# Running the whole first layer before attention: one scan, gate and depthwise path for all images, and a single 256-query attention path with its starting loads and call order

A Trainium2 kernel in Tile, reviewed for correctness before it was run.

## The reference

~~~python
import numpy as np
import jax
import jax.numpy as jnp
def _softmax(x, axis=-1):
    return jax.nn.softmax(x, axis=axis)
def _gelu(x):
    return jax.nn.gelu(x, approximate=True)
def _silu(x):
    return jax.nn.silu(x)
def _sigmoid(x):
    return jax.nn.sigmoid(x)
def _layernorm(x, axis=-1, eps=1e-5):
    m = jnp.mean(x, axis=axis, keepdims=True)
    v = jnp.var(x, axis=axis, keepdims=True)
    return (x - m) / jnp.sqrt(v + eps)
def _scatter_add(tgt, idx, src, axis=0):
    return tgt.at[idx].add(src)
def _segment_sum(src, seg, n):
    return jax.ops.segment_sum(src, seg, n)
kernel_name = 'mk_conv_seq_d2_conv_nhwc256_87b617'
def setup_inputs(seed: int = 0):
    np.random.seed(seed)
    _w = jnp.asarray
    def _rec_inputs():
        import jax
        import jax.numpy as jnp
        _gk = jax.random.key(seed)
        x = -0.0002928 + 1 * jax.random.normal(jax.random.fold_in(_gk, 1), (4, 64, 64, 256), jnp.float32)
        return x
    x = _rec_inputs()
    def _L0_conv_setup():
        import jax, jax.numpy as jnp
        import numpy as np
        import math
        DIM = 256
        INNER = 384
        DSTATE = 8
        DTRANK = 48
        WS = 2
        B, H, W = (4, 64, 64)
        EPS = 1e-05
        def _layernorm(x, g, b):
            mu = jnp.mean(x, axis=-1, keepdims=True)
            var = jnp.mean(jnp.square(x - mu), axis=-1, keepdims=True)
            return (x - mu) * jax.lax.rsqrt(var + EPS) * g + b
        def _window_partition(x, ws):
            b, h, w, c = x.shape
            x = x.reshape(b, h // ws, ws, w // ws, ws, c).transpose(0, 1, 3, 2, 4, 5)
            return x.reshape(-1, ws * ws, c)
        def _window_unpartition(x, ws, h, w, b):
            c = x.shape[-1]
            x = x.reshape(b, h // ws, w // ws, ws, ws, c).transpose(0, 1, 3, 2, 4, 5)
            return x.reshape(b, h, w, c)
        def _light_s6(x, xproj_W, dt_W, dt_b, A_log, D):
            proj = x @ xproj_W
            dt_raw = proj[..., :DTRANK]
            b_st = proj[..., DTRANK:DTRANK + DSTATE]
            c_st = proj[..., DTRANK + DSTATE:]
            dt = jax.nn.silu(dt_raw @ dt_W + dt_b)
            a = -jnp.exp(A_log)
            dA = jnp.exp(dt[..., None] * a)
            dBx = dt[..., None] * b_st[:, :, None, :] * x[..., None]
            def step(state, inp):
                dA_t, dBx_t, c_t = inp
                state = dA_t * state + dBx_t
                y = jnp.einsum('bcn,bn->bc', state, c_t)
                return (state, y)
            state0 = jnp.zeros((x.shape[0], x.shape[2], DSTATE), x.dtype)
            _, ys = jax.lax.scan(step, state0, (dA.transpose(1, 0, 2, 3), dBx.transpose(1, 0, 2, 3), c_st.transpose(1, 0, 2)))
            y = ys.transpose(1, 0, 2)
            return y + x * D
        key = jax.random.key(seed)
        ks = jax.random.split(key, 16)
        s = 0.02
        a = jnp.tile(jnp.arange(1, DSTATE + 1, dtype=jnp.float32)[None, :], (INNER, 1))
        A_log = jnp.log(a)
        dt_bias = jnp.full((INNER,), math.log(math.expm1(0.1)), dtype=jnp.float32)
        return {'x': jax.random.normal(ks[0], (B, H, W, DIM), jnp.float32), 'norm_g': jnp.ones((DIM,), jnp.float32), 'norm_b': jnp.zeros((DIM,), jnp.float32), 'in_proj_W': jax.random.normal(ks[1], (DIM, 2 * INNER), jnp.float32) * s, 'fwd_xproj_W': jax.random.normal(ks[2], (INNER, DTRANK + 2 * DSTATE), jnp.float32) * s, 'fwd_dt_W': jax.random.normal(ks[3], (DTRANK, INNER), jnp.float32) * s, 'fwd_dt_b': dt_bias, 'fwd_A_log': A_log, 'fwd_D': jnp.ones((INNER,), jnp.float32), 'bwd_xproj_W': jax.random.normal(ks[4], (INNER, DTRANK + 2 * DSTATE), jnp.float32) * s, 'bwd_dt_W': jax.random.normal(ks[5], (DTRANK, INNER), jnp.float32) * s, 'bwd_dt_b': dt_bias, 'bwd_A_log': A_log, 'bwd_D': jnp.ones((INNER,), jnp.float32), 'dw_kernel': jax.random.normal(ks[6], (3, 3, 1, INNER), jnp.float32) * s, 'pw_W': jax.random.normal(ks[7], (INNER, INNER), jnp.float32) * s, 'gate': jnp.zeros((INNER,), jnp.float32), 'out_W': jax.random.normal(ks[8], (INNER, DIM), jnp.float32) * s, 'norm2_g': jnp.ones((DIM,), jnp.float32), 'norm2_b': jnp.zeros((DIM,), jnp.float32), 'fuse_W1': jax.random.normal(ks[9], (DIM, 2 * DIM), jnp.float32) * s, 'fuse_b1': jnp.zeros((2 * DIM,), jnp.float32), 'fuse_W2': jax.random.normal(ks[10], (2 * DIM, DIM), jnp.float32) * s, 'fuse_b2': jnp.zeros((DIM,), jnp.float32)}
    _L0_conv_all = _L0_conv_setup()
    _L0_conv_in = {k: v for k, v in _L0_conv_all.items() if k in ('norm_g', 'norm_b', 'in_proj_W', 'fwd_xproj_W', 'fwd_dt_W', 'fwd_dt_b', 'fwd_A_log', 'fwd_D', 'bwd_xproj_W', 'bwd_dt_W', 'bwd_dt_b', 'bwd_A_log', 'bwd_D', 'dw_kernel', 'pw_W', 'gate', 'out_W', 'norm2_g', 'norm2_b', 'fuse_W1', 'fuse_b1', 'fuse_W2', 'fuse_b2', )}
    del _L0_conv_all
    def _L1_conv_setup():
        import jax, jax.numpy as jnp
        import numpy as np
        B, H, W, C = (8, 64, 64, 256)
        CK = C // 8
        key = jax.random.key(seed)
        ks = jax.random.split(key, 10)
        s = lambda fan_in: 1.0 / np.sqrt(fan_in)
        return {'x': jax.random.normal(ks[0], (B, H, W, C), dtype=jnp.float32), 'Wf': jax.random.normal(ks[1], (C, CK), dtype=jnp.float32) * s(C), 'bf': jnp.zeros((CK,), dtype=jnp.float32), 'Wg': jax.random.normal(ks[2], (C, CK), dtype=jnp.float32) * s(C), 'bg': jnp.zeros((CK,), dtype=jnp.float32), 'Wh': jax.random.normal(ks[3], (C, C), dtype=jnp.float32) * s(C), 'bh': jnp.zeros((C,), dtype=jnp.float32), 'Wo': jax.random.normal(ks[4], (C, C), dtype=jnp.float32) * s(C), 'bo': jnp.zeros((C,), dtype=jnp.float32), 'gamma': jax.random.normal(ks[5], (1,), dtype=jnp.float32)}
    _L1_conv_all = _L1_conv_setup()
    _L1_conv_in = {k: v for k, v in _L1_conv_all.items() if k in ('Wf', 'bf', 'Wg', 'bg', 'Wh', 'bh', 'Wo', 'bo', 'gamma', )}
    del _L1_conv_all
    return {
        "x": x,
        "L0_conv_norm_g": _L0_conv_in["norm_g"],
        "L0_conv_norm_b": _L0_conv_in["norm_b"],
        "L0_conv_in_proj_W": _L0_conv_in["in_proj_W"],
        "L0_conv_fwd_xproj_W": _L0_conv_in["fwd_xproj_W"],
        "L0_conv_fwd_dt_W": _L0_conv_in["fwd_dt_W"],
        "L0_conv_fwd_dt_b": _L0_conv_in["fwd_dt_b"],
        "L0_conv_fwd_A_log": _L0_conv_in["fwd_A_log"],
        "L0_conv_fwd_D": _L0_conv_in["fwd_D"],
        "L0_conv_bwd_xproj_W": _L0_conv_in["bwd_xproj_W"],
        "L0_conv_bwd_dt_W": _L0_conv_in["bwd_dt_W"],
        "L0_conv_bwd_dt_b": _L0_conv_in["bwd_dt_b"],
        "L0_conv_bwd_A_log": _L0_conv_in["bwd_A_log"],
        "L0_conv_bwd_D": _L0_conv_in["bwd_D"],
        "L0_conv_dw_kernel": _L0_conv_in["dw_kernel"],
        "L0_conv_pw_W": _L0_conv_in["pw_W"],
        "L0_conv_gate": _L0_conv_in["gate"],
        "L0_conv_out_W": _L0_conv_in["out_W"],
        "L0_conv_norm2_g": _L0_conv_in["norm2_g"],
        "L0_conv_norm2_b": _L0_conv_in["norm2_b"],
        "L0_conv_fuse_W1": _L0_conv_in["fuse_W1"],
        "L0_conv_fuse_b1": _L0_conv_in["fuse_b1"],
        "L0_conv_fuse_W2": _L0_conv_in["fuse_W2"],
        "L0_conv_fuse_b2": _L0_conv_in["fuse_b2"],
        "L1_conv_Wf": _L1_conv_in["Wf"],
        "L1_conv_bf": _L1_conv_in["bf"],
        "L1_conv_Wg": _L1_conv_in["Wg"],
        "L1_conv_bg": _L1_conv_in["bg"],
        "L1_conv_Wh": _L1_conv_in["Wh"],
        "L1_conv_bh": _L1_conv_in["bh"],
        "L1_conv_Wo": _L1_conv_in["Wo"],
        "L1_conv_bo": _L1_conv_in["bo"],
        "L1_conv_gamma": _L1_conv_in["gamma"],
    }
def reference(x, L0_conv_norm_g, L0_conv_norm_b, L0_conv_in_proj_W, L0_conv_fwd_xproj_W, L0_conv_fwd_dt_W, L0_conv_fwd_dt_b, L0_conv_fwd_A_log, L0_conv_fwd_D, L0_conv_bwd_xproj_W, L0_conv_bwd_dt_W, L0_conv_bwd_dt_b, L0_conv_bwd_A_log, L0_conv_bwd_D, L0_conv_dw_kernel, L0_conv_pw_W, L0_conv_gate, L0_conv_out_W, L0_conv_norm2_g, L0_conv_norm2_b, L0_conv_fuse_W1, L0_conv_fuse_b1, L0_conv_fuse_W2, L0_conv_fuse_b2, L1_conv_Wf, L1_conv_bf, L1_conv_Wg, L1_conv_bg, L1_conv_Wh, L1_conv_bh, L1_conv_Wo, L1_conv_bo, L1_conv_gamma):
    import jax
    import jax.numpy as jnp
    def _L0_conv_ref(x, norm_g, norm_b, in_proj_W, fwd_xproj_W, fwd_dt_W, fwd_dt_b, fwd_A_log, fwd_D, bwd_xproj_W, bwd_dt_W, bwd_dt_b, bwd_A_log, bwd_D, dw_kernel, pw_W, gate, out_W, norm2_g, norm2_b, fuse_W1, fuse_b1, fuse_W2, fuse_b2):
        import jax, jax.numpy as jnp
        import numpy as np
        import math
        DIM = 256
        INNER = 384
        DSTATE = 8
        DTRANK = 48
        WS = 2
        B, H, W = (4, 64, 64)
        EPS = 1e-05
        def _layernorm(x, g, b):
            mu = jnp.mean(x, axis=-1, keepdims=True)
            var = jnp.mean(jnp.square(x - mu), axis=-1, keepdims=True)
            return (x - mu) * jax.lax.rsqrt(var + EPS) * g + b
        def _window_partition(x, ws):
            b, h, w, c = x.shape
            x = x.reshape(b, h // ws, ws, w // ws, ws, c).transpose(0, 1, 3, 2, 4, 5)
            return x.reshape(-1, ws * ws, c)
        def _window_unpartition(x, ws, h, w, b):
            c = x.shape[-1]
            x = x.reshape(b, h // ws, w // ws, ws, ws, c).transpose(0, 1, 3, 2, 4, 5)
            return x.reshape(b, h, w, c)
        def _light_s6(x, xproj_W, dt_W, dt_b, A_log, D):
            proj = x @ xproj_W
            dt_raw = proj[..., :DTRANK]
            b_st = proj[..., DTRANK:DTRANK + DSTATE]
            c_st = proj[..., DTRANK + DSTATE:]
            dt = jax.nn.silu(dt_raw @ dt_W + dt_b)
            a = -jnp.exp(A_log)
            dA = jnp.exp(dt[..., None] * a)
            dBx = dt[..., None] * b_st[:, :, None, :] * x[..., None]
            def step(state, inp):
                dA_t, dBx_t, c_t = inp
                state = dA_t * state + dBx_t
                y = jnp.einsum('bcn,bn->bc', state, c_t)
                return (state, y)
            state0 = jnp.zeros((x.shape[0], x.shape[2], DSTATE), x.dtype)
            _, ys = jax.lax.scan(step, state0, (dA.transpose(1, 0, 2, 3), dBx.transpose(1, 0, 2, 3), c_st.transpose(1, 0, 2)))
            y = ys.transpose(1, 0, 2)
            return y + x * D
        b, h, w, _ = x.shape
        shortcut = x
        x_norm = _layernorm(x, norm_g, norm_b)
        xz = x_norm @ in_proj_W
        x_proj, z = (xz[..., :INNER], xz[..., INNER:])
        windows = _window_partition(x_proj, WS)
        y_fwd = _light_s6(windows, fwd_xproj_W, fwd_dt_W, fwd_dt_b, fwd_A_log, fwd_D)
        y_bwd = jnp.flip(_light_s6(jnp.flip(windows, 1), bwd_xproj_W, bwd_dt_W, bwd_dt_b, bwd_A_log, bwd_D), 1)
        y_ssm = _window_unpartition(0.5 * (y_fwd + y_bwd), WS, h, w, b)
        y_dw = jax.lax.conv_general_dilated(x_proj, dw_kernel, window_strides=(1, 1), padding='SAME', feature_group_count=INNER, dimension_numbers=('NHWC', 'HWIO', 'NHWC'))
        y_conv = jax.nn.gelu(y_dw @ pw_W, approximate=False)
        alpha = jax.nn.sigmoid(gate)
        y = alpha * y_ssm + (1.0 - alpha) * y_conv
        y = y * jax.nn.silu(z) @ out_W
        x_out = shortcut + y
        h2 = _layernorm(x_out, norm2_g, norm2_b)
        fuse = jax.nn.gelu(h2 @ fuse_W1 + fuse_b1, approximate=False) @ fuse_W2 + fuse_b2
        return x_out + fuse
    def _L1_conv_ref(x, Wf, bf, Wg, bg, Wh, bh, Wo, bo, gamma):
        import jax, jax.numpy as jnp
        import numpy as np
        B, H, W, C = (8, 64, 64, 256)
        CK = C // 8
        b, h, w, c = x.shape
        n = h * w
        xf = x.reshape(b, n, c)
        f = xf @ Wf + bf
        g = xf @ Wg + bg
        hh = xf @ Wh + bh
        scores = jnp.einsum('bnd,bmd->bnm', g, f)
        attn = jax.nn.softmax(scores, axis=-1)
        o = jnp.einsum('bnm,bmc->bnc', attn, hh)
        o = o @ Wo + bo
        out = gamma * o + xf
        return out.reshape(b, h, w, c)
    def _gn(v, G=32, eps=1e-5):
        B_, H_, W_, C_ = v.shape
        g = v.reshape(B_, H_, W_, G, C_ // G)
        m = jnp.mean(g, axis=(1, 2, 4), keepdims=True)
        s = jnp.var(g, axis=(1, 2, 4), keepdims=True)
        return ((g - m) / jnp.sqrt(s + eps)).reshape(v.shape)
    def _ln_c(v, eps=1e-6):
        m = jnp.mean(v, axis=-1, keepdims=True)
        s = jnp.var(v, axis=-1, keepdims=True)
        return (v - m) / jnp.sqrt(s + eps)
    def _ln_t(v, eps=1e-5):
        m = jnp.mean(v, axis=-1, keepdims=True)
        s = jnp.var(v, axis=-1, keepdims=True)
        return (v - m) / jnp.sqrt(s + eps)
    def _to_tokens(v):
        B_, H_, W_, C_ = v.shape
        return v.reshape(B_, H_ * W_, C_)
    def _from_tokens(t, like):
        return t.reshape(like.shape)
    x = _L0_conv_ref(x, L0_conv_norm_g, L0_conv_norm_b, L0_conv_in_proj_W, L0_conv_fwd_xproj_W, L0_conv_fwd_dt_W, L0_conv_fwd_dt_b, L0_conv_fwd_A_log, L0_conv_fwd_D, L0_conv_bwd_xproj_W, L0_conv_bwd_dt_W, L0_conv_bwd_dt_b, L0_conv_bwd_A_log, L0_conv_bwd_D, L0_conv_dw_kernel, L0_conv_pw_W, L0_conv_gate, L0_conv_out_W, L0_conv_norm2_g, L0_conv_norm2_b, L0_conv_fuse_W1, L0_conv_fuse_b1, L0_conv_fuse_W2, L0_conv_fuse_b2)
    x = _L1_conv_ref(x, L1_conv_Wf, L1_conv_bf, L1_conv_Wg, L1_conv_bg, L1_conv_Wh, L1_conv_bh, L1_conv_Wo, L1_conv_bo, L1_conv_gamma)
    return x
_drawn_inputs = setup_inputs
def setup_inputs(seed=0):
    import zlib
    import numpy as np
    out = dict(_drawn_inputs(seed))
    spreads = {'L0_conv_norm_g': (1.0, 0.2),
     'L0_conv_norm_b': (0.0, 0.1),
     'L0_conv_fwd_dt_b': (-2.2521684169769287, 0.2),
     'L0_conv_fwd_D': (1.0, 0.2),
     'L0_conv_bwd_dt_b': (-2.2521684169769287, 0.2),
     'L0_conv_bwd_D': (1.0, 0.2),
     'L0_conv_gate': (0.0, 0.1),
     'L0_conv_norm2_g': (1.0, 0.2),
     'L0_conv_norm2_b': (0.0, 0.1),
     'L0_conv_fuse_b1': (0.0, 0.1),
     'L0_conv_fuse_b2': (0.0, 0.1),
     'L1_conv_bf': (0.0, 0.1),
     'L1_conv_bg': (0.0, 0.1),
     'L1_conv_bh': (0.0, 0.1),
     'L1_conv_bo': (0.0, 0.1)}
    factors = {}
    for name, (base, spread) in spreads.items():
        noise = np.random.default_rng([zlib.crc32(name.encode()), seed]).standard_normal(out[name].shape)
        drawn = base * np.exp(spread * noise) if base else spread * noise
        out[name] = jnp.asarray(drawn.astype(out[name].dtype))
    for name, factor in factors.items():
        out[name] = (out[name] * factor).astype(out[name].dtype)
    return out
~~~

## The kernel before

This version passed the check below.

Parts that the change does not touch are left out, as marked.

~~~python
from contextlib import ExitStack
import concourse.bass as bass
import concourse.tile as tile
from concourse import mybir
from concourse.masks import make_identity
from concourse._compat import with_exitstack
F32 = mybir.dt.float32
AF = mybir.ActivationFunctionType
ALU = mybir.AluOpType
AX = mybir.AxisListType
PSUM = bass.MemoryType.PSUM
DRAM = bass.MemoryType.DRAM
P = 128
DIM = 256
INNER = 384
NST = 8
RANK = 48
KD = DIM // P
KI = INNER // P
KF = 2 * DIM // P
VBUF = 5
EBUF = 7
ROWS = 8
TOK = 512
CK = DIM // 8
EPS = 1e-5
SHARE = 0.85
RATE = 7.2
_VECS = [
# ... lines 30 to 37 left out
NVEC = _n
# ... lines 39 to 57 left out
):
    nc = tc.nc
    B, H, W, _ = x.shape
    NBLK = H // ROWS
    N = H * W
    const = ctx.enter_context(tc.tile_pool(name="const", bufs=1))
    dram = ctx.enter_context(tc.tile_pool(name="dram", bufs=1, space=DRAM))
    x1d = [dram.tile([P, 4 * DIM], F32, name=f"x1d{i}") for i in range(B * NBLK)]
    fgd = [dram.tile([P, TOK], F32, name=f"fgd{i}") for i in range(B * NBLK)]
    vod = [dram.tile([P, 4 * (DIM + 1)], F32, name=f"vod{i}") for i in range(B * NBLK)]
    ident = const.tile([P, P], F32, name="ident")
    make_identity(nc, ident)
    vec = const.tile([P, NVEC], F32, name="vec")
    nc.sync.dma_start(out=vec, in_=vecs)
    row = const.tile([P, DIM], F32, name="row")
    nc.scalar.dma_start(out=row, in_=rows[:, 0, :])
    def v(name, i=0, n=1):
        a = _AT[name][0] + i
        return vec[:, a : a + n]
    xv = x.rearrange("b (i wr t2) (wc t1) c -> b i t2 wr wc (t1 c)", t2=2, wr=ROWS // 2, t1=2)
    ov = out.rearrange("b (i wr t2) (wc t1) c -> b i t2 wr wc (t1 c)", t2=2, wr=ROWS // 2, t1=2)
    wp = ctx.enter_context(tc.tile_pool(name="w", bufs=1))
    win = wp.tile([P, KD, 2 * INNER], F32, name="win")
    nc.sync.dma_start(out=win, in_=w_in.rearrange("(k p) f -> p k f", p=P))
    wx = wp.tile([P, KI, P], F32, name="wx")
    nc.scalar.dma_start(out=wx, in_=w_x.rearrange("(k p) f -> p k f", p=P))
    wdt = wp.tile([P, INNER], F32, name="wdt")
    nc.scalar.dma_start(out=wdt, in_=w_dt)
    wpw = wp.tile([P, KI, INNER], F32, name="wpw")
    nc.sync.dma_start(out=wpw, in_=w_pw.rearrange("(k p) f -> p k f", p=P))
    wout = wp.tile([P, KI, DIM], F32, name="wout")
    nc.scalar.dma_start(out=wout, in_=w_out.rearrange("(k p) f -> p k f", p=P))
    wf1 = wp.tile([P, KD, 2 * DIM], F32, name="wf1")
    nc.sync.dma_start(out=wf1, in_=w1.rearrange("(k p) f -> p k f", p=P))
    wf2 = wp.tile([P, KF, DIM], F32, name="wf2")
    nc.scalar.dma_start(out=wf2, in_=w2.rearrange("(k p) f -> p k f", p=P))
    wfg = wp.tile([P, KD, P], F32, name="w_fg")
    for h, src in enumerate((w_f, w_g)):
        nc.scalar.dma_start(
            out=wfg[:, :, 64 * h : 64 * h + 64],
            in_=src.rearrange("(k p) f -> p k f", p=P)[:, :, 64 * h : 64 * h + 64],
        )
    one = ctx.enter_context(tc.tile_pool(name="one", bufs=1))
    two = ctx.enter_context(tc.tile_pool(name="two", bufs=2))
    three = ctx.enter_context(tc.tile_pool(name="three", bufs=3))
    st = ctx.enter_context(tc.tile_pool(name="st", bufs=4))
    vp = ctx.enter_context(tc.tile_pool(name="vp", bufs=VBUF))
    ep = ctx.enter_context(tc.tile_pool(name="ep", bufs=EBUF))
    ps = ctx.enter_context(tc.tile_pool(name="ps", bufs=3, space=PSUM))
    pss = ctx.enter_context(tc.tile_pool(name="pss", bufs=1, space=PSUM))
    pso = ctx.enter_context(tc.tile_pool(name="pso", bufs=1, space=PSUM))
    NKC = N // P
    QB = 256
    NQ = N // P
    NI = NKC // 4
    def bank():
        return ps.tile([P, TOK], F32, tag="ps", name="bank")
    def behind(ins, last):
        if last is not None:
            tc.add_manual_dep(
                ins.ins, last.ins.name,
                mybir.DependencyInfo(mybir.DependencyClass.NoSync, mybir.DependencyReason.DATA), reason="side by side",
            )
        return ins
    def pair(i):
        return pss.tile([P, 2, TOK], F32, tag=f"pair{i}", name=f"pair{i}")
    b_in = wp.tile([P, 2 * KI], F32, name="b_in")
    b_f1 = wp.tile([P, KF], F32, name="b_f1")
# ... lines 126 to 128 left out
    ):
        pb = bank()
        for f in range(nf):
            for k in range(KD):
                nc.tensor.matmul(
                    pb[:, f : f + 1], lhsT=wt[:, k, f * P : (f + 1) * P], rhs=v(vb, k),
                    start=(k == 0), stop=(k == KD - 1),
# ... lines 136 to 142 left out
    a_sc = wp.tile([P, 2, KI * NST], F32, name="a_sc")
# ... lines 144 to 146 left out
    dsum = wp.tile([P, KI], F32, name="dsum")
    nc.vector.tensor_tensor(dsum, v("D_f", 0, KI), v("D_b", 0, KI), ALU.add)
    alpha = wp.tile([P, KI], F32, name="alpha")
    nc.scalar.activation(alpha, v("gate", 0, KI), AF.Sigmoid)
    half_a = wp.tile([P, KI], F32, name="half_a")
    nc.vector.tensor_scalar(half_a, alpha, 0.5, None, ALU.mult)
    one_a = wp.tile([P, KI], F32, name="one_a")
    nc.vector.tensor_scalar(one_a, alpha, -1.0, 1.0, ALU.mult, ALU.add)
    b_fg = wp.tile([P, 1], F32, name="b_fg")
    nc.vector.tensor_copy(b_fg[:64, :], v("bf")[:64, :])
    nc.vector.tensor_copy(b_fg[64:, :], v("bg")[64:, :])
    mhalf = wp.tile([P, 4], F32, name="mhalf")
    nc.gpsimd.memset(mhalf, -0.5)
    wv = wp.tile([P, KD, DIM], F32, name="wv")
    bv = wp.tile([P, DIM], F32, name="bv")
    wh = one.tile([P, KD, DIM], F32, tag="ff", name="wh")
    nc.sync.dma_start(out=wh, in_=w_h.rearrange("(k p) f -> p k f", p=P))
    wo = one.tile([P, KD, DIM], F32, tag="zs", name="wo")
    nc.scalar.dma_start(out=wo, in_=w_o.rearrange("(k p) f -> p k f", p=P))
    whT = one.tile([P, KD, DIM], F32, tag="yz", name="whT")
    for k in range(KD):
        pw = bank()
        for j in range(KD):
            nc.tensor.transpose(pw[:, j * P : (j + 1) * P], wh[:, j, k * P : (k + 1) * P], ident)
        nc.scalar.copy(whT[:, k, :], pw[:, :DIM])
    for j in range(KD):
        pw = bank()
        for k in range(KD):
            nc.tensor.matmul(
                pw[:, :DIM], lhsT=whT[:, k, j * P : (j + 1) * P], rhs=wo[:, k, :],
                start=(k == 0), stop=(k == KD - 1),
            )
        nc.vector.tensor_scalar(wv[:, j, :], pw[:, :DIM], v("gamma"), None, ALU.mult)
    bhw = one.tile([P, KD, P], F32, tag="y", name="bhw")
    for k in range(KD):
        nc.vector.tensor_copy(bhw[:, k, :], v("bh", k).to_broadcast([P, P]))
    pb = bank()
    for k in range(KD):
        nc.tensor.matmul(
            pb[:, :DIM], lhsT=bhw[:, k, :], rhs=wo[:, k, :], start=(k == 0), stop=(k == KD - 1)
        )
    bo = one.tile([P, DIM], F32, tag="norm", name="bo")
    nc.scalar.dma_start(out=bo, in_=rows[:, 1, :])
    nc.vector.tensor_tensor(bv, pb[:, :DIM], bo, ALU.add)
    nc.vector.tensor_scalar(bv, bv, v("gamma"), None, ALU.mult)
    xp = wp.tile([P, KI, ROWS + 2, W + 2], F32, name="xp")
    nc.gpsimd.memset(xp, 0.0)
    dw = wp.tile([P, 9, P], F32, name="dw")
    wide = [ep.tile([P, 2 * TOK], F32, tag="eq", name="wide") for _ in range(2)]
    diags = [dw[:, j, :] for j in range(9)] + [t[:, a : a + P] for t in wide for a in range(0, 2 * TOK, P)]
    for j in range(9 * (KI - 1)):
        nc.vector.tensor_scalar(diags[j], ident, v("dw", j), None, ALU.mult)
    heads, steps, us, merged, gates, keys = {}, {}, {}, {}, {}, {}
    ready = {"head": -1, "halo": -1, "tail": -1}
    def layernorm(dst, src):
        stats = st.tile([P, 4, 6], F32, tag="stats", name="stats")
        mv = st.tile([P, 4, 2], F32, tag="mv", name="mv")
        for t in range(4):
            nc.vector.bn_stats(stats[:, t, :], src[:, t, :])
        for t in range(4):
            nc.vector.bn_aggr(mv[:, t, :], stats[:, t, :])
        ve = st.tile([P, 4], F32, tag="ve", name="ve")
        rstd = st.tile([P, 4], F32, tag="rstd", name="rstd")
        nc.gpsimd.tensor_scalar(ve, mv[:, :, 1], EPS, None, ALU.add)
        nc.gpsimd.tensor_tensor(rstd, ve, mhalf, ALU.pow)
        for t in range(4):
# ... lines 213 to 215 left out
    def to_channels(dst, src):
        for k in range(KD):
            pt = bank()
            for t in range(4):
                nc.tensor.transpose(pt[:, t * P : (t + 1) * P], src[:, t, k * P : (k + 1) * P], ident)
            nc.scalar.copy(dst[:, k, :], pt)
            yield 0.44
    def load_rows(dst, at):
        b, i = divmod(at, NBLK)
        for t2 in range(2):
            for wr in range(ROWS // 2):
                nc.sync.dma_start(
                    out=dst[wr * 32 : (wr + 1) * 32, 2 * t2 : 2 * t2 + 2, :].rearrange("p t c -> p (t c)"),
                    in_=xv[b, i, t2, wr],
                )
    def load_head(at):
        xt = one.tile([P, 4, DIM], F32, tag="norm", name="xt")
        load_rows(xt, at)
        heads[at] = xt
    def head(at):
# ... lines 236 to 238 left out
        xnT = two.tile([P, KD, TOK], F32, tag="xnT", name="xnT")
        yield from to_channels(xnT, xt)
        xc = three.tile([P, KI, TOK], F32, tag="xc", name="xc")
# ... lines 242 to 252 left out
    def gate(at, whole):
        xnT = heads[at][0]
        zs = one.tile([P, KI, TOK], F32, tag="zs", name="zs")
# ... lines 256 to 268 left out
    def prepare(at):
        _, xc = heads[at]
        pj = bank()
        for k in range(KI):
            nc.tensor.matmul(pj, lhsT=wx[:, k, :], rhs=xc[:, k, :], start=(k == 0), stop=(k == KI - 1))
        proj = one.tile([P, TOK], F32, tag="proj", name="proj")
        nc.scalar.copy(proj, pj)
        yield 2.58
        pbc = ps.tile([P, 4, 2, 64], F32, tag="ps", name="pbc")
        for t in range(4):
            nc.tensor.transpose(pbc[:, t].rearrange("p d e -> p (d e)"), proj[:, t * P : (t + 1) * P], ident)
        bc = two.tile([P, 4, 2, 2 * NST], F32, tag="bc", name="bc")
        nc.vector.tensor_copy(bc, pbc[:, :, :, RANK:])
        cbn = st.tile([P, 8, NST], F32, tag="cbn", name="cbn")
        bc8 = bc.rearrange("p t d e -> p (t d) e")
        nc.vector.tensor_tensor(cbn, bc8[:, :, :NST], bc8[:, :, NST:], ALU.mult)
        cb = st.tile([P, 8], F32, tag="cb", name="cb")
        nc.vector.tensor_reduce(cb, cbn, AX.X, ALU.add)
        yield 1.1
        dts = [two.tile([P, KI, TOK], F32, tag="dt", name="dt") for _ in range(2)]
        for f in range(KI):
            pds = [bank() for _ in range(2)]
            for d in range(2):
                nc.tensor.matmul(
                    pds[d], lhsT=wdt[64 * d : 64 * d + RANK, f * P : (f + 1) * P],
                    rhs=proj[64 * d : 64 * d + RANK, :], start=True, stop=True,
                )
            for d in range(2):
                nc.scalar.activation(
                    dts[d][:, f, :], pds[d], AF.Silu, bias=v("dt_b_b" if d else "dt_b_f", f)
                )
            if at >= NBLK:
                yield 1.1
        steps[at] = bc, cb, dts, {}
        if at < NBLK:
            yield 3.3
            if at > 0:
                yield from gate(at - 1, True)
        decays(at, 0, 0)
    def decays(at, n, d):
        _, _, dts, es = steps[at]
        e = three.tile([P, KI, 3 * P], F32, tag="e", name="e")
        lo = P * (1 - d)
        for f in range(KI):
            nc.scalar.activation(
                e[:, f, :], dts[d][:, f, lo : lo + 3 * P], AF.Exp,
                scale=a_sc[:, d, f * NST + n : f * NST + n + 1],
            )
        es[d, n] = e
    def inputs(at, d):
        _, xc = heads[at]
        dts = steps[at][2]
        u = two.tile([P, 4, INNER], F32, tag="u", name="u")
        for f in range(KI):
            uT = two.tile([P, TOK], F32, tag="uT", name="uT")
            nc.vector.tensor_tensor(uT, dts[d][:, f, :], xc[:, f, :], ALU.mult)
            pu = bank()
            for t in range(4):
                nc.tensor.transpose(pu[:, t * P : (t + 1) * P], uT[:, t * P : (t + 1) * P], ident)
            nc.scalar.copy(u[:, :, f * P : (f + 1) * P], pu.rearrange("p (t c) -> p t c", t=4))
            yield 1.04
        us[at, d] = u
    def scan(at, ensue):
        bc, cb, dts, es = steps[at]
        if at == 0:
            yield from inputs(at, 0)
        yield from inputs(at, 1)
        decays(at, 0, 1)
        u = us[at, 0], us[at, 1]
        y = one.tile([P, 4, INNER], F32, tag="y", name="y")
        for t in range(4):
            nc.scalar.activation(y[:, t, :], u[0][:, t, :], AF.Copy, scale=cb[:, 2 * t : 2 * t + 1])
        for t in range(4):
            nc.vector.scalar_tensor_tensor(
                y[:, t, :], u[1][:, t, :], cb[:, 2 * t + 1 : 2 * t + 2], y[:, t, :], ALU.mult, ALU.add
            )
            if t % 2:
                yield 1.1
        order = ((0, 1, 2, 3), (3, 2, 1, 0))
        hs = {}
        pairs = {}
        def place(d, j):
            if at >= NBLK:
                return bank()
            if j + d not in pairs:
                pairs[j + d] = pair((j + d) % 2)
            return pairs[j + d][:, d, :]
        def turned(d, j):
            n, k = divmod(j, 3)
            off = (order[d][k + 1] - (1 - d)) * P
            pa = place(d, j)
            for f in range(KI):
                nc.tensor.transpose(pa[:, f * P : (f + 1) * P], es[d, n][:, f, off : off + P], ident)
            return pa
        def decayed(d, j, pa):
            n, k = divmod(j, 3)
            t0 = order[d][k]
            p = three.tile([P, INNER], F32, tag="p", name="p")
            if k == 0:
                nc.vector.scalar_tensor_tensor(
                    p, pa[:, :INNER], bc[:, t0, d, n : n + 1], u[d][:, t0, :], ALU.mult, ALU.mult
                )
            else:
                nc.vector.tensor_tensor(p, pa[:, :INNER], hs[d], ALU.mult)
            return p
        def given(d, j, p):
            n, k = divmod(j, 3)
            t = order[d][k + 1]
            nc.vector.scalar_tensor_tensor(
                y[:, t, :], p, bc[:, t, d, NST + n : NST + n + 1], y[:, t, :], ALU.mult, ALU.add
            )
        def carried(d, j, p):
            n, k = divmod(j, 3)
            if k < 2:
                t = order[d][k + 1]
                hs[d] = three.tile([P, INNER], F32, tag="h", name="h")
                nc.vector.scalar_tensor_tensor(
                    hs[d], u[d][:, t, :], bc[:, t, d, n : n + 1], p, ALU.mult, ALU.add
                )
        early = at < NBLK
        pas = {}
        if early:
            pas[0, 0] = turned(0, 0)
        for j in range(3 * NST + 1):
            n, k = divmod(j, 3)
            first, second = j < 3 * NST, j > 0
            if early and k == 2 and n + 1 < NST:
                decays(at, n + 1, 1)
            if not early and first and k == 0 and n > 0:
                decays(at, n, 1)
            if first and k == 1 and n + 1 < NST:
                decays(at, n + 1, 0)
            if not early:
                if first:
                    pas[0, j] = turned(0, j)
                if second:
                    pas[1, j - 1] = turned(1, j - 1)
            p0 = decayed(0, j, pas.pop((0, j))) if first else None
            p1 = decayed(1, j - 1, pas.pop((1, j - 1))) if second else None
            if first:
                given(0, j, p0)
                if early:
                    if j + 1 < 3 * NST:
                        pas[0, j + 1] = turned(0, j + 1)
# ... lines 413 to 451 left out
    def merge(at):
        y = merged.pop(at)
        xc = heads[at][1]
        for f in range(KI):
# ... lines 456 to 459 left out
            yield 1.1
    def depthwise(ydw, dense):
        for f in range(KI):
            if f < dense:
                pc = bank()
                for tap in range(9):
                    dy, dx = divmod(tap, 3)
                    nc.tensor.matmul(
                        pc, lhsT=diags[9 * f + tap], rhs=xp[:, f, dy : dy + ROWS, dx : dx + W],
                        start=(tap == 0), stop=(tap == 8),
                    )
                    if tap in (2, 5):
                        yield 2.6
                nc.scalar.copy(ydw[:, f, :], pc)
                yield 2.6
                continue
            o = ydw[:, f, :].rearrange("p (r c) -> p r c", r=ROWS)
            for tap in range(9):
                dy, dx = divmod(tap, 3)
                x_tap = xp[:, f, dy : dy + ROWS, dx : dx + W]
                w_tap = v("dw", 9 * f + tap)
                if tap == 0:
                    nc.vector.tensor_scalar(o, x_tap, w_tap, None, ALU.mult)
                else:
                    nc.vector.scalar_tensor_tensor(o, x_tap, w_tap, o, ALU.mult, ALU.add)
                if tap % 3 == 2:
                    yield 2.0
    def tail(at):
        b, i = divmod(at, NBLK)
        zs, s = gates.pop(at), heads.pop(at)[1]
        xo = one.tile([P, 4, DIM], F32, tag="xo", name="xo")
        load_rows(xo, at)
        ydw = one.tile([P, KI, TOK], F32, tag="ff", name="ydw")
        yield from depthwise(ydw, KI - 1 if b == 0 else 1)
        if at + 1 < LAST:
            halo(at + 1)
            yield 0.0
        ready["halo"] = at + 1
        yz = one.tile([P, KI, TOK], F32, tag="yz", name="yz")
        for f in range(KI):
            pw = bank()
            for k in range(KI):
                nc.tensor.matmul(
                    pw, lhsT=wpw[:, k, f * P : (f + 1) * P], rhs=ydw[:, k, :],
                    start=(k == 0), stop=(k == KI - 1),
                )
# ... lines 506 to 514 left out
        for f in range(KI):
            nc.vector.scalar_tensor_tensor(
                yz[:, f, :], s[:, f, :], half_a[:, f : f + 1], yz[:, f, :], ALU.mult, ALU.add
            )
            nc.vector.tensor_tensor(yz[:, f, :], yz[:, f, :], zs[:, f, :], ALU.mult)
            yield 1.3
        for t2 in range(2):
            po = ps.tile([P, 2, DIM], F32, tag="ps", name="po")
            for t1 in range(2):
                t = 2 * t2 + t1
                for k in range(KI):
                    nc.tensor.matmul(
                        po[:, t1, :], lhsT=yz[:, k, t * P : (t + 1) * P], rhs=wout[:, k, :],
                        start=(k == 0), stop=(k == KI - 1),
# ... lines 529 to 531 left out
        h2 = one.tile([P, 4, DIM], F32, tag="norm", name="h2")
# ... lines 533 to 536 left out
        h2T = one.tile([P, KD, TOK], F32, tag="yz", name="h2T")
# ... lines 538 to 540 left out
        ff = one.tile([P, KF, TOK], F32, tag="ff", name="ff")
# ... lines 542 to 550 left out
        for t2 in range(2):
            pq = ps.tile([P, 2, DIM], F32, tag="ps", name="pq")
            for t1 in range(2):
                t = 2 * t2 + t1
                for k in range(KF):
                    nc.tensor.matmul(
                        pq[:, t1, :], lhsT=ff[:, k, t * P : (t + 1) * P], rhs=wf2[:, k, :],
                        start=(k == 0), stop=(k == KF - 1),
                    )
            nc.vector.tensor_tensor(xo[:, 2 * t2 : 2 * t2 + 2, :], pq, xo[:, 2 * t2 : 2 * t2 + 2, :], ALU.add)
            yield 4.0
        nc.sync.dma_start(out=x1d[at], in_=xo.rearrange("p t c -> p (t c)"))
        yield 0.0
        xT = one.tile([P, KD, TOK], F32, tag="ff", name="xT")
        yield from to_channels(xT, xo)
        pf = bank()
        for k in range(KD):
            nc.tensor.matmul(pf, lhsT=wfg[:, k, :], rhs=xT[:, k, :], start=(k == 0), stop=(k == KD - 1))
        fg = two.tile([P, TOK], F32, tag="uT", name="fg")
        nc.scalar.activation(fg, pf, AF.Identity, bias=b_fg)
        nc.sync.dma_start(out=fgd[at], in_=fg)
        yield 1.72
        vst = one.tile([P, 4, DIM + 1], F32, tag="yz", name="vst")
        nc.gpsimd.memset(vst[:, :, DIM : DIM + 1], 1.0)
        for t in range(4):
            po = bank()
            for k in range(KD):
                nc.tensor.matmul(
                    po[:, :DIM], lhsT=xT[:, k, t * P : (t + 1) * P], rhs=wv[:, k, :],
                    start=(k == 0), stop=(k == KD - 1),
                )
            nc.vector.tensor_tensor(vst[:, t, :DIM], po[:, :DIM], bv, ALU.add)
            yield 1.2
        nc.sync.dma_start(out=vod[at], in_=vst.rearrange("p t c -> p (t c)"))
    LAST = B * NBLK
    def side(at):
        if at >= NBLK:
            yield from gate(at - 1, False)
        if at + 1 < LAST:
            yield from head(at + 1)
        if at > 0:
            yield from tail(at - 1)
            ready["tail"] = at - 1
        elif at == 0:
            halo(0)
            ready["halo"] = 0
            load_head(2)
    def first_layer():
        beside = []
        def more():
            while beside:
                cost = next(beside[0], None)
                if cost is not None:
                    return cost
                beside.pop(0)
            return None
        def drain(what, at):
            while ready[what] < at:
                cost = more()
                if cost is None:
                    break
                yield cost
        load_head(0)
        yield from head(0)
        load_head(1)
        yield from prepare(0)
        for at in range(LAST):
            beside.append(side(at))
            def ensue():
                if at + 1 < LAST:
                    yield from drain("head", at + 1)
                    yield from prepare(at + 1)
            credit = 0.0
            for cost in scan(at, ensue):
                yield cost
                credit += SHARE * cost
                while credit > 0.0:
                    cost = more()
                    if cost is None:
                        break
                    credit -= cost
                    yield cost
            yield from drain("halo", at)
            if at + 1 < LAST:
                yield from inputs(at + 1, 0)
            yield from merge(at)
        yield from drain("tail", LAST - 2)
        yield from gate(LAST - 1, False)
        yield from tail(LAST - 1)
        ready["tail"] = LAST - 1
    layer = first_layer()
    gqs, vts, quarters = {}, {}, {}
    def quarter(b, pool, tag):
        fQ = pool.tile([P, N // 4], F32, tag=tag, name="fQ")
        for i in range(NBLK):
            nc.sync.dma_start(
                out=fQ[CK * (i % 4) : CK * (i % 4 + 1), (i // 4) * TOK : (i // 4 + 1) * TOK],
                in_=fgd[b * NBLK + i][:CK, :],
            )
        quarters[b] = fQ
    def load_queries(b, q):
        gq = two.tile([P, P], F32, tag="gq", name="gq")
        i, t = divmod(q, 4)
        for r in range(4):
            nc.sync.dma_start(
                out=gq[CK * r : CK * (r + 1), :], in_=fgd[b * NBLK + i][64 : 64 + CK, t * P : (t + 1) * P]
            )
        gqs[b, q] = gq
    def load_values(b, q, n):
        vt = vp.tile([P, 2, DIM + 1], F32, tag="vt", name="vt")
        a = 2 * (n % 2) * (DIM + 1)
        nc.sync.dma_start(
            out=vt.rearrange("p t c -> p (t c)"), in_=vod[b * NBLK + n // 2][:, a : a + 2 * (DIM + 1)]
        )
        vts[b, q, n] = vt
    def weights(b, q, es):
        fQ, gq = quarters[b], gqs.pop((b, q))
        for g in range(2):
            pr = [pair(i) for i in range(2)]
            with tc.high_priority():
                last = None
                for s in range(4):
                    at = g * TOK + s * P
                    for r in (2, 3, 0, 1):
                        ins = nc.tensor.matmul(
                            pr[r // 2][:, r % 2, s * P : (s + 1) * P], lhsT=fQ[CK * r : CK * (r + 1), at : at + P],
                            rhs=gq[CK * r : CK * (r + 1), :], start=True, stop=True,
                        )
                        last = behind(ins, last)
            mx = two.tile([P, 2, P], F32, tag="mx", name="mx")
            for a in range(2):
                e = ep.tile([P, 2, TOK], F32, tag="eq", name="eq")
                nc.scalar.copy(e, pr[a])
                nc.vector.tensor_reduce(
                    mx[:, a, :], pr[a].rearrange("p r (s q) -> p q (r s)", s=4), AX.X, ALU.max
                )
                es.append(e)
            if g == 0:
                mx0 = mx
            yield
            yield
        nc.vector.tensor_tensor(mx0, mx0, mx, ALU.max)
        pm = pair(0)
        for c in range(2):
            nc.tensor.transpose(pm[:, 0, c * P : (c + 1) * P], mx0[:, c, :], ident)
        nm = st.tile([P, 1], F32, tag="nm", name="nm")
        nc.vector.tensor_reduce(nm, pm[:, 0, :QB], AX.X, ALU.max, negate=True)
        nmb = two.tile([P, P], F32, tag="nb", name="nmb")
        nc.vector.tensor_copy(nmb, nm.to_broadcast([P, P]))
        pn = pair(1)
        nc.tensor.matmul(pn[:, 0, :P], lhsT=nmb, rhs=ident, start=True, stop=True)
        nb = two.tile([P, P], F32, tag="nb", name="nb")
        nc.scalar.copy(nb, pn[:, 0, :P])
        for n, e in enumerate(es):
            e8 = e.rearrange("p r (s q) -> p (r s) q", s=4)
            nc.vector.tensor_tensor(e8, e8, nb.unsqueeze(1).broadcast_to([P, 8, P]), ALU.add)
            nc.scalar.activation(e, e, AF.Exp)
            yield
    debt = [0.0]
    def fill(us):
        debt[0] += us
        while debt[0] > 0:
            cost = next(layer, None)
            if cost is None:
                debt[0] = 0.0
                break
            debt[0] -= cost
    def until(at):
        while ready["tail"] < at and next(layer, None) is not None:
            pass
    SLOTS = (
        (three, "xc"), (three, "e"), (two, "u"), (two, "dt"), (one, "y"), (one, "yz"), (three, "xc"), (three, "e"),
        (three, "xc"), (three, "e"), (two, "u"), (two, "dt"), (two, "xnT"), (two, "xnT"), (one, "ff"), (one, "zs"),
    )
    def load_late_queries(b, q):
        gq = three.tile([P, QB], F32, tag="h", name="gq")
        for r in range(4):
            nc.sync.dma_start(
                out=gq[CK * r : CK * (r + 1), :],
                in_=fgd[b * NBLK + q // 2][64 : 64 + CK, (q % 2) * QB : (q % 2 + 1) * QB],
            )
        gqs[b, q] = gq
    def load_late_values(b, q, n):
        g, r = divmod(n, 4)
        vt = vp.tile([P, 2, DIM + 1], F32, tag="vt", name="vt")
        a = 2 * (g % 2) * (DIM + 1)
        nc.sync.dma_start(
            out=vt.rearrange("p t c -> p (t c)"),
            in_=vod[b * NBLK + 4 * (g // 2) + r][:, a : a + 2 * (DIM + 1)],
        )
        vts[b, q, n] = vt
    def late_weights(b, q, odd, es):
        if b not in quarters:
            quarter(b, one, "norm" if b % 2 else "xo")
        fQ, gq = quarters[b], gqs.pop((b, q))
        mx = two.tile([P, 2, QB], F32, tag="uT", name="mx")
        for g in range(4):
# ... lines 748 to 755 left out
            for a in range(2):
                pool, tag = SLOTS[8 * odd + 2 * g + a]
                e = pool.tile([P, 2, 2, QB], F32, tag=tag, name="eT")
# ... lines 759 to 769 left out
        m2 = two.tile([P, QB], F32, tag="mx", name="m2")
# ... lines 771 to 774 left out
        nm = st.tile([P, 2], F32, tag="nm", name="nm")
# ... lines 776 to 778 left out
        wide = three.tile([P, 2, P], F32, tag="p", name="nmb")
# ... lines 780 to 787 left out
        nb = two.tile([P, QB], F32, tag="mx", name="nb")
# ... lines 789 to 795 left out
    def outcome(b, q, res, sums):
        i, t = divmod(q, 4)
        for c, acc in enumerate(sums):
            rg = st.tile([P, 1], F32, tag="rg", name="rg")
# ... lines 800 to 802 left out
        for wr in range(ROWS // 2):
            nc.sync.dma_start(
                out=ov[b, i, t // 2, wr][:, a : a + len(sums) * DIM],
                in_=res[wr * 32 : (wr + 1) * 32].rearrange("p t c -> p (t c)"),
            )
    def load_rest(b, q, pool, tag, n):
        i, t = divmod(q, 4)
        res = pool.tile([P, n, DIM], F32, tag=tag, name="res")
        nc.sync.dma_start(
            out=res.rearrange("p t c -> p (t c)"), in_=x1d[b * NBLK + i][:, t * DIM : (t + n) * DIM]
        )
        return res
    def attend_late(b, q, odd, es, beside, after):
        res = load_rest(b, 2 * q, one, "proj", 2)
        first = bank() if odd else pso.tile([P, TOK], F32, tag="pso", name="acc")
        sums = [first, bank()]
        for n in range(16):
            if n + 4 < 16:
                load_late_values(b, q, n + 4)
            elif after:
                load_late_values(*after, n + 4 - 16)
            g, r = divmod(n, 4)
            e, vt = es[2 * g + r // 2], vts.pop((b, q, n))
            for s in range(2):
                for c in range(2):
                    nc.tensor.matmul(
                        sums[c][:, : DIM + 1], lhsT=e[:, r % 2, s, c * P : (c + 1) * P], rhs=vt[:, s, :],
                        start=(n == 0 and s == 0), stop=(n == 15 and s == 1),
                    )
            if beside:
                next(beside, None)
        outcome(b, 2 * q, res, sums)
    def attend(b, q, es, beside, following):
        res = load_rest(b, q, two, "res", 1)
        acc = pso.tile([P, TOK], F32, tag="pso", name="acc")
        for k in range(NI):
            for h in range(2):
                n = 2 * k + h
                if n + 4 < 2 * NI:
                    load_values(b, q, n + 4)
                else:
                    following(n + 4 - 2 * NI)
                vt = vts.pop((b, q, n))
                for s in range(2):
                    a = (2 * h + s) * P
                    nc.tensor.matmul(
                        acc[:, : DIM + 1], lhsT=es[k // 2][:, k % 2, a : a + P], rhs=vt[:, s, :],
                        start=(n == 0 and s == 0), stop=(n == 2 * NI - 1 and s == 1),
                    )
            next(beside, None)
            fill(RATE)
        outcome(b, q, res, [acc])
    def ensuing(b, q):
        a = b * (NQ // 2) + q + 1
        return divmod(a, NQ // 2) if a < B * NQ // 2 else None
    def twice(pieces):
        while True:
            for _ in range(2):
                if next(pieces, 0) == 0:
                    return
            yield
    until(NBLK - 1)
    quarter(0, one, "fQ")
    load_queries(0, 0)
    for n in range(4):
        load_values(0, 0, n)
    es = []
    for _ in weights(0, 0, es):
        fill(RATE)
    a = 0
    while True:
        b, q = divmod(a, NQ)
        b1, q1 = divmod(a + 1, NQ)
        if q1 == 0:
            until((b1 + 1) * NBLK - 1)
        ahead = []
        late = ready["tail"] == LAST - 1 and q1 % 2 == 0
        if late:
            n0 = (b1, q1 // 2)
            load_late_queries(*n0)
            beside = twice(late_weights(*n0, 0, ahead))
            attend(b, q, es, beside, lambda n: load_late_values(*n0, n))
            es = ahead
            break
        if q1 == 0:
            quarter(b1, one, "fQ")
        load_queries(b1, q1)
        attend(b, q, es, weights(b1, q1, ahead), lambda n: load_values(b1, q1, n))
        es = ahead
        a += 1
    odd, block = 0, n0
    while block:
        after = ensuing(*block)
        beside, ahead = None, []
        if after:
            load_late_queries(*after)
            beside = late_weights(*after, 1 - odd, ahead)
        attend_late(*block, odd, es, beside, after)
        odd, block, es = 1 - odd, after, ahead
def _chunks(a, n):
    import numpy as np
    a = np.asarray(a)
    return a.reshape(n, P, -1).transpose(1, 0, 2).reshape(P, -1)
def _layout(i):
    import numpy as np
    L0 = {k[8:]: np.asarray(v) for k, v in i.items() if k.startswith("L0_conv_")}
    L1 = {k[8:]: np.asarray(v) for k, v in i.items() if k.startswith("L1_conv_")}
    def twice(bias, extra):
        t = np.zeros((P, 1), np.float32)
        for r in (0, 64):
            t[r : r + CK, 0] = bias
            t[r + CK, 0] = extra
        return t
    def wide(w):
        t = np.zeros((DIM, P), np.float32)
        t[:, 0:CK] = w
        t[:, 64 : 64 + CK] = w
        return t
    cols = {
        "norm_g": _chunks(L0["norm_g"], KD),
# ... lines 923 to 958 left out
def kernel(**inputs):
# ... lines 960 to 966 left out
    for name, a in _layout(inputs).items():
        a = _np.ascontiguousarray(a)
        arrays[f"in_{name}_dram"] = a
        args.append(
            nc.dram_tensor(f"in_{name}_dram", a.shape, _mybir.dt.from_np(a.dtype), kind="ExternalInput").ap()
        )
    shape = inputs["x"].shape
    args.append(nc.dram_tensor("out_0_dram", shape, _mybir.dt.float32, kind="ExternalOutput").ap())
# ... lines 975 to 979 left out
~~~

## The change

The change drops the overlapped 128-query attention of the early images, along with its tile pool `ep` and the helpers `load_queries`, `load_values`, `weights` and `attend`. Every image now takes the first-layer path that image 0 already used: paired PSUM banks in the scan, the gate inside `prepare`, and two of the three depthwise channel groups on TensorE. All attention then runs through `late_weights` and `attend_late`. Queries and the first four value tiles of block (0, 0) are fetched ahead, the first layer is run to its end, and the weights of the first block are computed.

~~~diff
--- before.py
+++ after.py
@@ -101,9 +101,8 @@
     two = ctx.enter_context(tc.tile_pool(name="two", bufs=2))
     three = ctx.enter_context(tc.tile_pool(name="three", bufs=3))
     st = ctx.enter_context(tc.tile_pool(name="st", bufs=4))
     vp = ctx.enter_context(tc.tile_pool(name="vp", bufs=VBUF))
-    ep = ctx.enter_context(tc.tile_pool(name="ep", bufs=EBUF))
     ps = ctx.enter_context(tc.tile_pool(name="ps", bufs=3, space=PSUM))
     pss = ctx.enter_context(tc.tile_pool(name="pss", bufs=1, space=PSUM))
     pso = ctx.enter_context(tc.tile_pool(name="pso", bufs=1, space=PSUM))
     NKC = N // P
@@ -190,12 +189,11 @@
     nc.vector.tensor_tensor(bv, pb[:, :DIM], bo, ALU.add)
     nc.vector.tensor_scalar(bv, bv, v("gamma"), None, ALU.mult)
     xp = wp.tile([P, KI, ROWS + 2, W + 2], F32, name="xp")
     nc.gpsimd.memset(xp, 0.0)
-    dw = wp.tile([P, 9, P], F32, name="dw")
-    wide = [ep.tile([P, 2 * TOK], F32, tag="eq", name="wide") for _ in range(2)]
-    diags = [dw[:, j, :] for j in range(9)] + [t[:, a : a + P] for t in wide for a in range(0, 2 * TOK, P)]
-    for j in range(9 * (KI - 1)):
+    dw = wp.tile([P, 18, P], F32, name="dw")
+    diags = [dw[:, j, :] for j in range(18)]
+    for j in range(18):
         nc.vector.tensor_scalar(diags[j], ident, v("dw", j), None, ALU.mult)
     heads, steps, us, merged, gates, keys = {}, {}, {}, {}, {}, {}
     ready = {"head": -1, "halo": -1, "tail": -1}
     def layernorm(dst, src):
@@ -296,15 +294,12 @@
             for d in range(2):
                 nc.scalar.activation(
                     dts[d][:, f, :], pds[d], AF.Silu, bias=v("dt_b_b" if d else "dt_b_f", f)
                 )
-            if at >= NBLK:
-                yield 1.1
         steps[at] = bc, cb, dts, {}
-        if at < NBLK:
-            yield 3.3
-            if at > 0:
-                yield from gate(at - 1, True)
+        yield 3.3
+        if at > 0:
+            yield from gate(at - 1, True)
         decays(at, 0, 0)
     def decays(at, n, d):
         _, _, dts, es = steps[at]
         e = three.tile([P, KI, 3 * P], F32, tag="e", name="e")
@@ -347,10 +342,8 @@
         order = ((0, 1, 2, 3), (3, 2, 1, 0))
         hs = {}
         pairs = {}
         def place(d, j):
-            if at >= NBLK:
-                return bank()
             if j + d not in pairs:
                 pairs[j + d] = pair((j + d) % 2)
             return pairs[j + d][:, d, :]
         def turned(d, j):
@@ -384,9 +377,9 @@
                 hs[d] = three.tile([P, INNER], F32, tag="h", name="h")
                 nc.vector.scalar_tensor_tensor(
                     hs[d], u[d][:, t, :], bc[:, t, d, n : n + 1], p, ALU.mult, ALU.add
                 )
-        early = at < NBLK
+        early = True
         pas = {}
         if early:
             pas[0, 0] = turned(0, 0)
         for j in range(3 * NST + 1):
@@ -489,9 +482,9 @@
         zs, s = gates.pop(at), heads.pop(at)[1]
         xo = one.tile([P, 4, DIM], F32, tag="xo", name="xo")
         load_rows(xo, at)
         ydw = one.tile([P, KI, TOK], F32, tag="ff", name="ydw")
-        yield from depthwise(ydw, KI - 1 if b == 0 else 1)
+        yield from depthwise(ydw, 2)
         if at + 1 < LAST:
             halo(at + 1)
             yield 0.0
         ready["halo"] = at + 1
@@ -583,10 +576,8 @@
             yield 1.2
         nc.sync.dma_start(out=vod[at], in_=vst.rearrange("p t c -> p (t c)"))
     LAST = B * NBLK
     def side(at):
-        if at >= NBLK:
-            yield from gate(at - 1, False)
         if at + 1 < LAST:
             yield from head(at + 1)
         if at > 0:
             yield from tail(at - 1)
@@ -647,66 +638,8 @@
                 out=fQ[CK * (i % 4) : CK * (i % 4 + 1), (i // 4) * TOK : (i // 4 + 1) * TOK],
                 in_=fgd[b * NBLK + i][:CK, :],
             )
         quarters[b] = fQ
-    def load_queries(b, q):
-        gq = two.tile([P, P], F32, tag="gq", name="gq")
-        i, t = divmod(q, 4)
-        for r in range(4):
-            nc.sync.dma_start(
-                out=gq[CK * r : CK * (r + 1), :], in_=fgd[b * NBLK + i][64 : 64 + CK, t * P : (t + 1) * P]
-            )
-        gqs[b, q] = gq
-    def load_values(b, q, n):
-        vt = vp.tile([P, 2, DIM + 1], F32, tag="vt", name="vt")
-        a = 2 * (n % 2) * (DIM + 1)
-        nc.sync.dma_start(
-            out=vt.rearrange("p t c -> p (t c)"), in_=vod[b * NBLK + n // 2][:, a : a + 2 * (DIM + 1)]
-        )
-        vts[b, q, n] = vt
-    def weights(b, q, es):
-        fQ, gq = quarters[b], gqs.pop((b, q))
-        for g in range(2):
-            pr = [pair(i) for i in range(2)]
-            with tc.high_priority():
-                last = None
-                for s in range(4):
-                    at = g * TOK + s * P
-                    for r in (2, 3, 0, 1):
-                        ins = nc.tensor.matmul(
-                            pr[r // 2][:, r % 2, s * P : (s + 1) * P], lhsT=fQ[CK * r : CK * (r + 1), at : at + P],
-                            rhs=gq[CK * r : CK * (r + 1), :], start=True, stop=True,
-                        )
-                        last = behind(ins, last)
-            mx = two.tile([P, 2, P], F32, tag="mx", name="mx")
-            for a in range(2):
-                e = ep.tile([P, 2, TOK], F32, tag="eq", name="eq")
-                nc.scalar.copy(e, pr[a])
-                nc.vector.tensor_reduce(
-                    mx[:, a, :], pr[a].rearrange("p r (s q) -> p q (r s)", s=4), AX.X, ALU.max
-                )
-                es.append(e)
-            if g == 0:
-                mx0 = mx
-            yield
-            yield
-        nc.vector.tensor_tensor(mx0, mx0, mx, ALU.max)
-        pm = pair(0)
-        for c in range(2):
-            nc.tensor.transpose(pm[:, 0, c * P : (c + 1) * P], mx0[:, c, :], ident)
-        nm = st.tile([P, 1], F32, tag="nm", name="nm")
-        nc.vector.tensor_reduce(nm, pm[:, 0, :QB], AX.X, ALU.max, negate=True)
-        nmb = two.tile([P, P], F32, tag="nb", name="nmb")
-        nc.vector.tensor_copy(nmb, nm.to_broadcast([P, P]))
-        pn = pair(1)
-        nc.tensor.matmul(pn[:, 0, :P], lhsT=nmb, rhs=ident, start=True, stop=True)
-        nb = two.tile([P, P], F32, tag="nb", name="nb")
-        nc.scalar.copy(nb, pn[:, 0, :P])
-        for n, e in enumerate(es):
-            e8 = e.rearrange("p r (s q) -> p (r s) q", s=4)
-            nc.vector.tensor_tensor(e8, e8, nb.unsqueeze(1).broadcast_to([P, 8, P]), ALU.add)
-            nc.scalar.activation(e, e, AF.Exp)
-            yield
     debt = [0.0]
     def fill(us):
         debt[0] += us
         while debt[0] > 0:
@@ -831,28 +764,8 @@
                     )
             if beside:
                 next(beside, None)
         outcome(b, 2 * q, res, sums)
-    def attend(b, q, es, beside, following):
-        res = load_rest(b, q, two, "res", 1)
-        acc = pso.tile([P, TOK], F32, tag="pso", name="acc")
-        for k in range(NI):
-            for h in range(2):
-                n = 2 * k + h
-                if n + 4 < 2 * NI:
-                    load_values(b, q, n + 4)
-                else:
-                    following(n + 4 - 2 * NI)
-                vt = vts.pop((b, q, n))
-                for s in range(2):
-                    a = (2 * h + s) * P
-                    nc.tensor.matmul(
-                        acc[:, : DIM + 1], lhsT=es[k // 2][:, k % 2, a : a + P], rhs=vt[:, s, :],
-                        start=(n == 0 and s == 0), stop=(n == 2 * NI - 1 and s == 1),
-                    )
-            next(beside, None)
-            fill(RATE)
-        outcome(b, q, res, [acc])
     def ensuing(b, q):
         a = b * (NQ // 2) + q + 1
         return divmod(a, NQ // 2) if a < B * NQ // 2 else None
     def twice(pieces):
@@ -860,38 +773,19 @@
             for _ in range(2):
                 if next(pieces, 0) == 0:
                     return
             yield
-    until(NBLK - 1)
-    quarter(0, one, "fQ")
-    load_queries(0, 0)
+    block = (0, 0)
+    load_late_queries(*block)
     for n in range(4):
-        load_values(0, 0, n)
+        load_late_values(*block, n)
     es = []
-    for _ in weights(0, 0, es):
-        fill(RATE)
-    a = 0
-    while True:
-        b, q = divmod(a, NQ)
-        b1, q1 = divmod(a + 1, NQ)
-        if q1 == 0:
-            until((b1 + 1) * NBLK - 1)
-        ahead = []
-        late = ready["tail"] == LAST - 1 and q1 % 2 == 0
-        if late:
-            n0 = (b1, q1 // 2)
-            load_late_queries(*n0)
-            beside = twice(late_weights(*n0, 0, ahead))
-            attend(b, q, es, beside, lambda n: load_late_values(*n0, n))
-            es = ahead
-            break
-        if q1 == 0:
-            quarter(b1, one, "fQ")
-        load_queries(b1, q1)
-        attend(b, q, es, weights(b1, q1, ahead), lambda n: load_values(b1, q1, n))
-        es = ahead
-        a += 1
-    odd, block = 0, n0
+    until(LAST - 2)
+    chain = late_weights(*block, 0, es)
+    until(LAST - 1)
+    for _ in chain:
+        pass
+    odd = 0
     while block:
         after = ensuing(*block)
         beside, ahead = None, []
         if after:
~~~

## The check

The check is the build for the chip, then a run in the instruction-level simulator with its race detector on. The run must end, and the outputs must be finite and agree with the reference within bounds. The ways it can end:

A. it passes
B. a data race: two accesses to the same memory (SBUF, PSUM or DRAM) that nothing orders, a PSUM bank conflict among them
C. a semaphore race: a wait that different increments can meet, or an increment or clear that is not ordered with a wait and can change what the wait sees
D. deadlock or hang: instructions wait on each other for ever, whether the build finds the cycle, the simulator stops, or the run times out
E. NaN or inf turns up in an output or on the way
F. wrong values: finite, but they differ from the reference by more than the check allows
G. a read of memory that was never written or still holds another tile's data, or an access out of bounds
H. the build refuses the kernel: no space, an operand or instruction that the hardware rules do not allow, or a check of the builder such as low-precision accumulation
I. the chip stops the program with an error

## The review, before the run

**Order of the final section (least trust).** `layer = first_layer()` only creates a generator. Nothing of the first layer is traced until `next(layer, None)` runs inside `until`. The old code called `until(NBLK - 1)` first and loaded queries and values afterwards. The new code runs `block = (0, 0)`, `load_late_queries(*block)`, four times `load_late_values(*block, n)`, and only then `until(LAST - 2)`.

- With b=0, q=0, the four query DMAs read `fgd[0][64:96, 0:256]`. The only writer of that tile is `nc.sync.dma_start(out=fgd[at], in_=fg)` in `tail(0)`, which is traced later.
- With n=0..3, `divmod(n, 4)` gives g=0 and r=0..3, so the value DMAs read columns 0..513 of `vod[0]` to `vod[3]`. Their only writers are the last lines of `tail(0)` to `tail(3)`, also traced later.

Dependencies follow traced order. These reads have no earlier writer, so no read-after-write edge exists. The later stores instead wait on the reads as write-after-read. Both sides are ordered, so this is not a race: the read is firmly placed before the data exists.

`fgd` and `vod` are internal DRAM tiles, not inputs, and nothing else initialises them. If DRAM tiles take slots too, at the read they have not even received a slot by a first write. Either the builder or the simulator refuses the read, or NaN enters `gq` and four `vt` tiles. From there it would reach the scores and the output of the first 256 queries.

`chain = late_weights(...)` does not repair this. It is lazy, so its `quarter(0, one, "xo")` correctly runs after `until(LAST - 1)`. But it takes `gqs.pop((0, 0))`, which was loaded too early. Later blocks load through `after`, once the layer is done, and are sound.

**Slots held across the layer.** `gq` takes one of three "h" slots for the whole first layer. In the scan each old `hs[d]` is read by `decayed` before `carried` writes the new one, so two live tiles fit the two remaining slots. `vp` has five slots and only "vt" uses it. Four are held, and the first pass of `attend_late` needs the fifth.

**Late slots.** `SLOTS` over both parities needs xc 3, e 3, u 2, dt 2, xnT 2, and one each of y, yz, ff and zs. This matches the pools. The key tiles alternate "xo" and "norm". Image 2 reuses "xo" only after the last `late_weights` of image 0.

**First layer for images 1 to 3.** `prepare(at)` now always runs `gate(at - 1, True)`, covering 0 to LAST-2. `gate(LAST - 1, False)` remains at the end. Each `gates.pop(at)` in `tail` therefore has exactly one producer. The "zs", "dt", "e" and "p" patterns are those that passed for image 0.

**PSUM.** `pair0` and `pair1` take two banks each, "ps" three and "pso" one: eight in all, the eight banks per partition that the Trainium skill's "PSUM — Partial Sum Buffer" page gives. The pair scheme in `place` is image 0's.

**Depthwise.** `dw` holds 18 diagonals, all written. `depthwise(ydw, 2)` indexes at most 9*1+8 = 17. The third group stays on VectorE.

**Space and shapes.** Removing `ep` frees 7 × 4 KiB per partition, while `dw` grows by 4.5 KiB. `load_rest` with two rows of 256 fits "proj".

**Numerics.** The late softmax and the PSUM start/stop flags are unchanged.

The likely report is a read of unwritten memory. The alternatives are the same mistake surfacing as NaN, or as a build-time complaint or stall over a tile that has no slot.

A 0.04, B 0.02, C 0.01, D 0.10, E 0.13, F 0.02, G 0.60, H 0.07, I 0.01

Forecast: G

## The result

The version produced NaN or inf.

~~~text
NonfiniteError: fgd0_92 has 8192 nan elements, 100%
~~~

## The repair

A later version passed the same check. Against the failing version:

~~~diff
--- before.py
+++ after.py
@@ -769,23 +769,23 @@
         a = b * (NQ // 2) + q + 1
         return divmod(a, NQ // 2) if a < B * NQ // 2 else None
     def twice(pieces):
         while True:
             for _ in range(2):
                 if next(pieces, 0) == 0:
                     return
             yield
     block = (0, 0)
+    es = []
+    until(LAST - 2)
     load_late_queries(*block)
     for n in range(4):
         load_late_values(*block, n)
-    es = []
-    until(LAST - 2)
     chain = late_weights(*block, 0, es)
     until(LAST - 1)
     for _ in chain:
         pass
     odd = 0
     while block:
         after = ensuing(*block)
         beside, ahead = None, []
         if after:
~~~

## Which parts matter

Each of these was run through the same check:

- only the part of the repair at lines 778 to 778 (from `load_late_queries(*block)`) of the failing version: passed the check

## Why

The fault is the order of the calls at the end of the kernel. `layer = first_layer()` only makes a generator, and none of its instructions are emitted until `until` calls `next(layer, None)`. The failing version emits these lines before the first such call:

```
block = (0, 0)
load_late_queries(*block)
for n in range(4):
    load_late_values(*block, n)
es = []
until(LAST - 2)
```

With b = 0 and q = 0, `load_late_queries` issues four DMAs, one per `r`. All four read the same part of `fgd[0]`: rows `64 : 64 + CK`, which is 64 to 95, and columns 0 to 255. That is 32 × 256 = 8192 elements, the count in `fgd0_92 has 8192 nan elements, 100%`.

The only store to that tile is `nc.sync.dma_start(out=fgd[at], in_=fg)` in `tail(0)`. It is emitted later, from inside `until(LAST - 2)`. `fgd[0]` is an internal DRAM tile that nothing else writes, so the simulator's fill for unwritten memory, NaN, is all the DMA finds.

Tile derives dependencies from the order in which instructions are emitted. A read with no earlier writer gets nothing to wait for, and the later store is the one made to wait on the read. The synchronisation is therefore consistent, and it is consistent with the wrong order. No race is reported.

The four `load_late_values` calls make the same mistake. With n = 0 to 3 they read columns 0 to 513 of `vod[0]` to `vod[3]`, which are stored only at the ends of `tail(0)` to `tail(3)`. The report stops at `fgd0_92`, so no run shows these reads failing by themselves. It also does not say which of the four query DMAs was caught.

The working lines of the repair are the two put ahead of `load_late_queries(*block)` at line 778, and of these `until(LAST - 2)` is the one that acts. `LAST` is 4 × 8 = 32, so the call runs the layer until `ready["tail"]` reaches 30. By then tails 0 to 30 have been emitted, the stores to `fgd[0]` and `vod[0]` to `vod[3]` among them. The prefetches now come after their writers and depend on them. This cures the fault, because the loads fetch the computed queries and values.

That part alone passed the check. The removal of the later `es = []` and `until(LAST - 2)` is tidying. Left in place, the first makes a fresh empty list before `es` is used, and the second finds its condition already met.

`chain = late_weights(*block, 0, es)` was not at fault. It too is a generator, and it starts only in `for _ in chain`, after `until(LAST - 1)`.

By the code, moving the loads below `until(LAST - 1)` would serve as well (not run).

## On a chip

Yes, by the code: the DMAs would complete and copy whatever bytes lay in that DRAM scratch, so the attention for the first 256 queries of image 0 would use queries and four value tiles that the run had not yet computed. Nothing in the code would raise an error; no run on a chip is shown, and what the scratch would hold is not known.

## The review in hindsight

The review named the cause and chose another letter. It decided on the cause at "Nothing of the first layer is traced until `next(layer, None)` runs inside `until`", and it worked out the region `fgd[0][64:96, 0:256]`, whose 8192 elements match the message. It also ruled out a race correctly, since both sides are ordered in the wrong sequence.

The review held both outcomes open with "Either the builder or the simulator refuses the read, or NaN enters", which was right. The letter went wrong at "The likely report is a read of unwritten memory": no line was given for preferring that report to NaN. The simulator fills never-written memory with NaN. `fgd[0]` is an internal DRAM tile of F32 that had not been written at all, so the NaN fill was the rule that applied, and E should have stood above G.

The remark that the tiles "have not even received a slot by a first write" was used to keep a build failure or stall open. The run went past that point: the build did not stop on this read, and the check found the tile's contents to be NaN.

## What to carry to other kernels

When a kernel emits its instructions through Python generators, read order from where each generator is advanced (`next`, `for`, `yield from`) and not from where it is made. After any change that moves prefetches, list the DRAM scratch tiles each one reads and check that the call emitting their stores comes earlier. Automatic dependency tracking cannot help here: it orders a later store after the early read and reports no race. In the simulator, a fresh F32 DRAM scratch tile read before its first write shows up as NaN.
